# A change to a kernel

A Trainium2 kernel in raw Bass. Each change is traced through the code before it is run; then its result is given, and at the end why.

## The inputs

From the reference program:

~~~python
kernel_name = 'mk_perceiver_d4_seqx_r4_7c42d2'
~~~

The reference program's inputs, by name, type and shape:

~~~text
x: float32 [16, 64, 256]
ctx_512: float32 [16, 1601, 128]
L0_xattn_ln1_g: float32 [256]
L0_xattn_ln1_b: float32 [256]
L0_xattn_ln2_g: float32 [256]
L0_xattn_ln2_b: float32 [256]
L0_xattn_a1_wq: float32 [16, 256, 32]
L0_xattn_a1_wk: float32 [16, 256, 32]
L0_xattn_a1_wv: float32 [16, 256, 32]
L0_xattn_a1_li1_w: float32 [512, 256]
L0_xattn_a1_li1_b: float32 [256]
L0_xattn_a1_lnx_g: float32 [256]
L0_xattn_a1_lnx_b: float32 [256]
L0_xattn_a1_lny_g: float32 [256]
L0_xattn_a1_lny_b: float32 [256]
L0_xattn_a1_ln3_g: float32 [256]
L0_xattn_a1_ln3_b: float32 [256]
L0_xattn_a1_li2_w: float32 [256, 1024]
L0_xattn_a1_li2_b: float32 [1024]
L0_xattn_a1_li3_w: float32 [1024, 256]
L0_xattn_a1_li3_b: float32 [256]
L0_xattn_a2_wq: float32 [16, 256, 32]
L0_xattn_a2_wk: float32 [16, 128, 32]
L0_xattn_a2_wv: float32 [16, 128, 32]
L0_xattn_a2_li1_w: float32 [512, 256]
L0_xattn_a2_li1_b: float32 [256]
L0_xattn_a2_lnx_g: float32 [256]
L0_xattn_a2_lnx_b: float32 [256]
L0_xattn_a2_lny_g: float32 [128]
L0_xattn_a2_lny_b: float32 [128]
L0_xattn_a2_ln3_g: float32 [256]
L0_xattn_a2_ln3_b: float32 [256]
L0_xattn_a2_li2_w: float32 [256, 1024]
L0_xattn_a2_li2_b: float32 [1024]
L0_xattn_a2_li3_w: float32 [1024, 256]
L0_xattn_a2_li3_b: float32 [256]
L0_attn_Wq: float32 [256, 256]
L0_attn_Wk: float32 [256, 256]
L0_attn_Wv: float32 [256, 256]
L0_attn_Wo: float32 [256, 256]
L0_attn_lq1: float32 [16]
L0_attn_lk1: float32 [16]
L0_attn_lq2: float32 [16]
L0_attn_lk2: float32 [16]
L0_attn_ln_g: float32 [32]
L0_attn_ln_b: float32 [32]
L0_ffn_router_W: float32 [256, 8]
L0_ffn_router_b: float32 [8]
L0_ffn_ln_g: float32 [8, 256]
L0_ffn_ln_b: float32 [8, 256]
L0_ffn_W1: float32 [8, 256, 1024]
L0_ffn_b1: float32 [8, 1024]
L0_ffn_W2: float32 [8, 1024, 256]
L0_ffn_b2: float32 [8, 256]
L1_xattn_Wq: float32 [256, 256]
L1_xattn_bq: float32 [256]
L1_xattn_Wk: float32 [128, 256]
L1_xattn_bk: float32 [256]
L1_xattn_Wv: float32 [128, 256]
L1_xattn_bv: float32 [256]
L1_xattn_Wo: float32 [256, 256]
L1_xattn_bo: float32 [256]
L1_attn_norm_w: float32 [256]
L1_attn_norm_b: float32 [256]
L1_attn_W_in: float32 [256, 512]
L1_attn_W_gate: float32 [256, 512]
L1_attn_W_dt: float32 [512, 512]
L1_attn_b_dt: float32 [512]
L1_attn_W_B: float32 [512, 16]
L1_attn_W_C: float32 [512, 16]
L1_attn_A_log: float32 [512, 16]
L1_attn_W_out: float32 [512, 256]
L1_ffn_router_w: float32 [8, 256]
L1_ffn_w1_w: float32 [8, 1024, 256]
L1_ffn_w1_b: float32 [8, 1024]
L1_ffn_w2_w: float32 [8, 256, 1024]
L1_ffn_w2_b: float32 [8, 256]
L1_ffn_wg_w: float32 [8, 1024, 256]
L1_ffn_wg_b: float32 [8, 1024]
L2_xattn_Wq: float32 [256, 256]
L2_xattn_bq: float32 [256]
L2_xattn_Wk: float32 [128, 256]
L2_xattn_bk: float32 [256]
L2_xattn_Wv: float32 [128, 256]
L2_xattn_bv: float32 [256]
L2_attn_key_w: float32 [256, 256]
L2_attn_key_b: float32 [256]
L2_attn_vq_w: float32 [512, 256]
L2_attn_out_w: float32 [256, 256]
L2_attn_out_b: float32 [256]
L2_ffn_W_gate: float32 [256, 8]
L2_ffn_W1: float32 [8, 256, 1024]
L2_ffn_b1: float32 [8, 1024]
L2_ffn_W2: float32 [8, 1024, 256]
L2_ffn_b2: float32 [8, 256]
L3_xattn_Wq: float32 [256, 256]
L3_xattn_Wkv: float32 [512, 128]
L3_xattn_Wo: float32 [256, 256]
L3_attn_ln_gamma: float32 [256]
L3_attn_ln_beta: float32 [256]
L3_attn_w_qkv: float32 [256, 3072]
L3_attn_w_out: float32 [1024, 256]
L3_attn_b_out: float32 [256]
L3_ffn_router_prob: float32 [4, 512, 4]
L3_ffn_norm_w: float32 [256]
L3_ffn_norm_b: float32 [256]
L3_ffn_q_w: float32 [256, 256]
L3_ffn_q_b: float32 [256]
L3_ffn_k_w: float32 [256, 256]
L3_ffn_k_b: float32 [256]
L3_ffn_v_w: float32 [256, 256]
L3_ffn_v_b: float32 [256]
L3_ffn_o_w: float32 [256, 256]
L3_ffn_o_b: float32 [256]
~~~

## The kernel

This version passes the check below. Parts that the changes do not touch are left out, as marked.

~~~python
from contextlib import ExitStack
import concourse.bass as bass
from concourse import mybir
LAYERS = (0, 1, 2, 3, 4, 5, 6, 7, 8, 9, 10, 11)
F32 = mybir.dt.float32
F32R = mybir.dt.float32r
U32 = mybir.dt.uint32
ALU = mybir.AluOpType
ACT = mybir.ActivationFunctionType
AX_X = mybir.AxisListType.X
P = 128
BATCH, SEQ, DIM = 16, 64, 256
TOKENS = BATCH * SEQ
TILES = TOKENS // P
HALVES = TOKENS // 512
DC = DIM // P
KEYS, CDIM = 1601, 128
KT = -(-KEYS // P)
# ... lines 19 to 21 left out
BANKS = 8
# ... lines 23 to 25 left out
        self.sem = sem
        self.past = 0
    def at(self, n):
        return n + self.past
    def passed(self, n):
        self.past += n
class Core:
# ... lines 33 to 36 left out
        self.PS = hold.enter_context(nc.psum_tensor("PS", [P, BANKS, 512], F32))
        self.X = self.sb(hold, "residual", [P, TILES, DIM])
        self.ident = self.sb(hold, "ident", [P, P])
        self.ones_row = self.sb(hold, "ones_row", [1, P])
    def sb(self, own, name, shape, dtype=F32):
        self.serial += 1
        return own.enter_context(self.nc.sbuf_tensor(f"{name}_{self.serial}", shape, dtype))
    def semaphores(self, name, n):
        return [self.semaphore(f"{name}_{u}") for u in range(n)]
    def semaphore(self, name):
        if name not in self.known:
            self.known[name] = Count(self.hold.enter_context(self.nc.semaphore(name)))
        return self.known[name]
class Weights(dict):
    loads = ()
def weights(core, own, pre="", **shapes):
# ... lines 53 to 55 left out
    for name, shape in shapes.items():
# ... lines 57 to 68 left out
        def _(sp):
            for dst, src, landed in loads:
                sp.dma_start(dst, src).then_inc(landed.sem, 16)
# ... lines 72 to 74 left out
def normalize(core, src, dst, gain=None, shift=None, loads=(), clear=None, turned=None):
    nc, PS = core.nc, core.PS
    step, var_ready, dev_ready = core.semaphore("norm_step"), core.semaphore("variance_ready"), core.semaphore("deviation_ready")
    cleared, stats_done, inverted = core.semaphore("zero_ready"), core.semaphore("norm_stats"), core.semaphore("deviation_inverted")
    tile_halves = [range(h * TILES // HALVES, (h + 1) * TILES // HALVES) for h in range(HALVES)]
    ready, by_act, by_dve = core.semaphore("fill_ready"), core.semaphore("fill_taken_act"), core.semaphore("fill_taken_dve")
    fills = 0
    if turned is not None:
        to, to_gain, to_shift = turned
# ... lines 84 to 90 left out
    with ExitStack() as own:
# ... lines 92 to 95 left out
        with nc.Block() as block:
# ... lines 97 to 99 left out
                def _(pool):
                    nc.gpsimd.memset(clear[:], 0.0).then_inc(cleared.sem, 1)
                    pool.wait_ge(cleared.sem, cleared.at(1))
            @block.vector
            def _(dve):
# ... lines 105 to 115 left out
                for h, tiles in enumerate(tile_halves):
                    at = slice(tiles[0], tiles[-1] + 1)
                    dve.wait_ge(dev_ready.sem, dev_ready.at(h + 1))
                    nc.vector.reciprocal(rstd[:, at], rstd[:, at]).then_inc(inverted.sem, 1)
                    dve.wait_ge(inverted.sem, inverted.at(h + 1))
                    for t in tiles:
                        if gain is None:
                            nc.vector.tensor_scalar(dst[:, t, :], src[:, t, :], moments[:, t, 0:1], rstd[:, t:t + 1],
                                                    ALU.subtract, ALU.mult).then_inc(step.sem, 1)
                        else:
                            nc.vector.scalar_tensor_tensor(dst[:, t, :], src[:, t, :], moments[:, t, 0:1], gain[:],
                                                           ALU.subtract, ALU.mult).then_inc(step.sem, 1)
# ... lines 128 to 154 left out
            def _(act):
# ... lines 156 to 162 left out
                for f in act_fills:
                    c, out, bank = place(f)
                    act.wait_ge(ready.sem, ready.at(f + 1))
                    nc.scalar.activation(out, bank, ACT.Identity,
                                         bias=0.0 if to_gain is None else to_shift[:, c:c + 1],
                                         scale=1.0 if to_gain is None else to_gain[:, c:c + 1]).then_inc(by_act.sem, 1)
# ... lines 169 to 179 left out
    def _(act):
        wait_weights(core, act)
        for f in range(0, fills, 2):
            act.wait_ge(ready.sem, ready.at(f + 1))
            act_op(f).then_inc(by_act.sem, 1)
    @block.vector
    def _(dve):
        wait_weights(core, dve)
        for f in range(1, fills, 2):
            dve.wait_ge(ready.sem, ready.at(f + 1))
            dve_op(f).then_inc(by_dve.sem, 1)
# ... lines 191 to 194 left out
def turn(core, src, chunks, dst, gain=None, shift=None):
    nc, PS = core.nc, core.PS
    ready, by_act, by_dve = core.semaphore("fill_ready"), core.semaphore("fill_taken_act"), core.semaphore("fill_taken_dve")
# ... lines 198 to 201 left out
    def act_op(f):
        c, out, bank = place(f)
        return nc.scalar.activation(out, bank, ACT.Identity,
                                    bias=0.0 if shift is None else shift[:, c:c + 1],
                                    scale=1.0 if gain is None else gain[:, c:c + 1])
    def dve_op(f):
        c, out, bank = place(f)
# ... lines 209 to 212 left out
    with nc.Block() as block:
        @block.tensor
        def _(pe):
            for f in range(fills):
                c, half = f // HALVES, f % HALVES
                wait_bank(pe, f, by_act, by_dve)
                for j in range(4):
                    last = nc.tensor.transpose(PS[:, f % BANKS, j * P:(j + 1) * P],
                                               src[:, half * 4 + j, c * P:(c + 1) * P], core.ident[:])
                last.then_inc(ready.sem, 1)
# ... lines 223 to 226 left out
def linear_turned(core, src, w, dst, bias=None, func=ACT.Identity, rows=P, stores=()):
    nc, PS = core.nc, core.PS
    ready, by_act, by_dve = core.semaphore("fill_ready"), core.semaphore("fill_taken_act"), core.semaphore("fill_taken_dve")
    kc = src.shape[1]
    fills = dst.shape[1] * HALVES
# ... lines 232 to 236 left out
        m, out, bank = place(f)
        return nc.scalar.activation(out, bank, func, bias=0.0 if bias is None else bias[:, m:m + 1])
    def dve_op(f):
        m, out, bank = place(f)
# ... lines 241 to 263 left out
            def _(act):
                wait_weights(core, act)
                for f in range(fills):
                    act.wait_ge(ready.sem, ready.at(f + 1))
                    act_op(f).then_inc(by_act.sem, 1)
# ... lines 269 to 274 left out
def linear_rows(core, src, w, dst, bias=None, base=None):
    nc, PS = core.nc, core.PS
    ready, taken = core.semaphore("rows_ready"), core.semaphore("rows_taken")
    kc, n_all = src.shape[1], dst.shape[2]
    cuts = [(n, min(512, n_all - n)) for n in range(0, n_all, 512)]
    fills = [(t, n, k) for t in range(TILES) for n, k in cuts]
    with nc.Block() as block:
# ... lines 282 to 292 left out
                                            start=(c == 0 and bias is None), stop=(c == kc - 1))
                last.then_inc(ready.sem, 1)
        @block.vector
        def _(dve):
            for f, (t, n, k) in enumerate(fills):
                dve.wait_ge(ready.sem, ready.at(f + 1))
                if base is None:
                    ins = nc.vector.tensor_copy(dst[:, t, n:n + k], PS[:, f % BANKS, 0:k])
                else:
                    ins = nc.vector.tensor_tensor(dst[:, t, n:n + k], PS[:, f % BANKS, 0:k], base[:, t, n:n + k],
                                                  ALU.add)
                ins.then_inc(taken.sem, 1)
    ready.passed(len(fills))
    taken.passed(len(fills))
def vector_steps(core, steps):
    nc, step = core.nc, core.semaphore("vector_step")
    with nc.Block() as block:
        @block.vector
        def _(dve):
            wait_weights(core, dve)
            for n, run in enumerate(steps):
                if n:
                    dve.wait_ge(step.sem, step.at(n))
                run().then_inc(step.sem, 1)
    step.passed(len(steps))
def add(core, dst, a, b):
# ... lines 319 to 485 stand in the diff
    stored.passed(16 * len(pairs))
    if pairs:
        @block.sync
        def _(sp):
            for dst, src in pairs:
                sp.dma_start(dst, src).then_inc(stored.sem, 16)
            sp.wait_ge(stored.sem, whole)
def store(core, pairs):
    with core.nc.Block() as block:
        start_stores(core, block, pairs)
PRODUCTS = ((0, 0), (0, 1), (1, 0))
class ContextRoom:
    def __init__(self, core, own, y_bufs, chunks, blocks, spare=()):
        self.y = [core.sb(own, "context_rows", [P, KT, CDIM]) for _ in range(y_bufs - len(spare))] + list(spare)
        self.landed = core.semaphores("context_landed", y_bufs)
        self.blocks = blocks
        self.q_tile = core.sb(own, "q_tile", [P, 2, chunks, blocks * SEQ])
        self.loads = [load for slot in range(y_bufs) for load in self.rows(core, slot, slot)]
    def rows(self, core, b, slot):
        context, t = core.dram["ctx_512"], self.y[slot]
        return [(t[:, 0:KT - 1, :], context[bass.ds(b, 1), 0:(KT - 1) * P, :].rearrange("a (k p) c -> p (a k) c", p=P),
                 self.landed[slot]),
                (t[0:KLAST, KT - 1, :], context[bass.ds(b, 1), (KT - 1) * P:KEYS, :].rearrange("a p c -> p (a c)"),
                 self.landed[slot])]
def context_attention(core, room, qT, queries, q_fills, q_cols, norm, gain, wv_of, sums, pairs, heads_in, per_group, unroll,
                      scale, d_out):
    nc, PS = core.nc, core.PS
    y, y_bufs, y_landed, q_tile, blocks = room.y, len(room.y), room.landed, room.q_tile, room.blocks
# ... lines 514 to 517 left out
    q_staged = core.semaphores("tile_staged", 2)
    s_ready, m_ready, e_done = core.semaphore("scores_ready"), core.semaphore("max_ready"), core.semaphore("exps_ready")
    turned, t_act, t_dve = core.semaphore("squares_turned"), core.semaphore("lead_taken"), core.semaphore("rest_taken")
    y_lead, y_split, y_begun = core.semaphore("context_lead"), core.semaphore("context_split"), core.semaphore("split_begun")
    o_ready, o_taken = core.semaphore("weighted_ready"), core.semaphore("weighted_taken")
    f_ready, f_taken, step = core.semaphore("out_ready"), core.semaphore("out_taken"), core.semaphore("softmax_step")
    sum_done, inv_done = core.semaphore("row_sum_ready"), core.semaphore("row_scale_ready")
    turns = BATCH // unroll
    steps_all = BATCH * pairs
    per_turn = unroll * pairs
    groups_all = steps_all // per_group
    groups_batch = pairs // per_group
    groups = unroll * groups_batch
    wide = per_group * P
    even = KEYS + KEYS % 2
    halves = (slice(0, 1024), slice(1024, KEYS))
    ahead = q_fills + 4
    per_step = ahead // pairs
    ring = 2 if per_step == 1 else 3
    kept = 2 if per_step == 1 else 4
    parts = [list(range(KT))[KT * n // per_group:KT * (n + 1) // per_group] for n in range(per_group)]
    S = PS[:, 0:4, :].rearrange("p b n -> p (b n)")
    O_ps = PS[:, 7, 0:wide]
# ... lines 541 to 544 left out
    with ExitStack() as own:
        yp = [core.sb(own, "context_part", [P, kept, KT, CDIM], F32R) for _ in range(2)]
        yT = [core.sb(own, "context_turned", [P, 2, even], F32R) for _ in range(2)]
        qs = [core.sb(own, "queries", [P, 2, pairs * P], F32R) for _ in range(2)]
        probs = core.sb(own, "probs", [P, 2, KEYS])
        probsT = [core.sb(own, "probs_turned", [P, 2, KT, wide], F32R) for _ in range(2)]
        OT = core.sb(own, "weighted", [P, 2, wide])
# ... lines 552 to 556 left out
        top = core.sb(own, "row_max", [P, 2, 2])
        bias = core.sb(own, "minus_max", [P, 2])
        total = core.sb(own, "row_sum", [P, per_turn, 2])
        warm = core.sb(own, "warm", [1, 1])
        inverse = core.sb(own, "row_scale", [P, 4, per_group])
        def brings(it, local):
            return not (isinstance(it, int) and it == turns - 1 and local >= per_turn - pairs)
        def fill_number(it, local, at):
            n = it * per_turn + local
            if isinstance(n, int) and n == 0:
                return ahead + at - 2
            missing = max(0, local - (per_turn - pairs)) if isinstance(it, int) and it == turns - 1 else 0
# ... lines 569 to 573 left out
        def place(it, local, at):
            return fill_number(it if isinstance(it, int) else 2, local, at) % ring
# ... lines 576 to 617 left out
        def act_bring(act, e, b, number, bank):
            (lead, _), fill, factor = brought(e, b, bank)
            act.wait_ge(turned.sem, turned.at(number + 1))
            if factor is None:
                nc.scalar.copy(lead, fill).then_inc(t_act.sem, 1)
            else:
                nc.scalar.activation(lead, fill, ACT.Identity, scale=factor[:, 0:1]).then_inc(t_act.sem, 1)
        def dve_bring(dve, e, b, number, bank):
            (lead, rest), fill, factor = brought(e, b, bank)
            dve.wait_ge(t_act.sem, t_act.at(number + 1))
            if factor is None:
                nc.vector.tensor_tensor(rest, fill, lead, ALU.subtract).then_inc(t_dve.sem, 1)
            else:
                nc.vector.scalar_tensor_tensor(rest, fill, factor[:, 0:1], lead, ALU.mult,
                                               ALU.subtract).then_inc(t_dve.sem, 1)
# ... lines 633 to 642 left out
        def pe_scores(pe, it, local, first):
# ... lines 644 to 647 left out
            for half in range(2):
# ... lines 649 to 657 left out
                last.then_inc(s_ready.sem, 1)
# ... lines 659 to 667 left out
        def pe_weighted(pe, it, local, blocks):
# ... lines 669 to 672 left out
            if blocks[0] == 0:
                pe.wait_ge(t_dve.sem, t_dve.at(turn_number(it, local - 1, 3) + 3))
                pe.wait_ge(y_split.sem, y_split.at(it * unroll + back // pairs + 1))
                pe.wait_ge(o_taken.sem, o_taken.at(it * groups + back // per_group + 1))
# ... lines 677 to 681 left out
            if blocks[-1] == KT - 1:
                last.then_inc(o_ready.sem, 1)
        def pe_out(pe, it, local):
# ... lines 685 to 687 left out
            pe.wait_ge(o_taken.sem, o_taken.at(g + 2))
# ... lines 689 to 699 left out
        def act_turn(act, it, local, half):
            for j in (2 * half, 2 * half + 1):
                out, bank = turned_part(0, it, local, j)
                act.wait_ge(turned.sem, turned.at(turn_number(it, local, j) + 1))
                nc.scalar.copy(out, bank).then_inc(t_act.sem, 1)
        def act_exp(act, it, local, half):
# ... lines 706 to 708 left out
            nc.scalar.activation(probs[:, local % 2, cols], S[:, cols], ACT.Exp, bias=bias[:, local % 2:local % 2 + 1],
                                 scale=scale, accum_out=total[:, local, half:half + 1]).then_inc(e_done.sem, 1)
# ... lines 711 to 717 left out
        def dve_stats(dve, b, part):
            slot, n = landed_slot(b), b[0] * unroll + b[1]
            ks = stats_parts[part]
# ... lines 721 to 843 left out
        def split_rows(pool, it, u):
            b, slot, v = (it, u), landed_slot((it, u)), u % kept
            cuts = ((slice(0, P), slice(0, KT - 1)), (slice(0, KLAST), slice(KT - 1, KT)))
            if norm:
# ... lines 848 to 851 left out
                wide = [(y[slot][r, k, :], moments[r, k, 0:1], rstd[r, k].unsqueeze(2), [r.stop, k.stop - k.start, CDIM])
# ... lines 853 to 867 left out
            for n, (r, k) in enumerate(cuts):
                ins = nc.gpsimd.tensor_tensor(yp[1][r, v, k, :], y[slot][r, k, :], yp[0][r, v, k, :], ALU.subtract)
# ... lines 870 to 883 left out
            def _(pool):
                for u in range(unroll):
                    split_rows(pool, 0, u)
                with pool.Fori(1, turns) as it:
                    for u in range(unroll):
                        split_rows(pool, it, u)
            @block.tensor
            def _(pe):
                wait_weights(core, pe)
                run(pe, pe_step, pe_bring)
            @block.scalar
            def _(act):
                wait_weights(core, act)
                nc.scalar.activation(warm[:], core.ident[0:1, 0:1], ACT.Exp)
                run(act, act_step, act_bring)
# ... lines 899 to 944 left out
def turn_sums(core, sums, pairs, d, dst, shift, loads=()):
    nc, PS = core.nc, core.PS
    ready, by_act, by_dve = core.semaphore("fill_ready"), core.semaphore("fill_taken_act"), core.semaphore("fill_taken_dve")
    chunks = pairs * d // P
    flat = sums[:].rearrange("p b h d -> p b (h d)")
# ... lines 950 to 954 left out
        bank = PS[:, f % BANKS, :].rearrange("p (b a s) -> p b a s", b=4, a=2)[:, :, half, :]
# ... lines 956 to 970 left out
        def _(act):
            wait_weights(core, act)
            for f in range(0, fills, 2):
                act.wait_ge(ready.sem, ready.at(f + 1))
                for half in range(2):
                    out, bank, bias = place(f, half)
                    nc.scalar.activation(out, bank, ACT.Identity, bias=bias).then_inc(by_act.sem, 1)
        @block.vector
        def _(dve):
            wait_weights(core, dve)
            for f in range(1, fills, 2):
                dve.wait_ge(ready.sem, ready.at(f + 1))
                for half in range(2):
                    out, bank, bias = place(f, half)
                    nc.vector.tensor_scalar(out, bank, bias, None, ALU.add).then_inc(by_dve.sem, 1)
    for s in (ready, by_act, by_dve):
        s.passed(fills)
def mlp(core, pre, rows, extra=[]):
# ... lines 989 to 995 left out
        normalize(core, rows, hat, loads=w.loads + extra, turned=(hatT, w["ln3_g"], w["ln3_b"]))
        linear_turned(core, hatT, w["li2_w"], inner, w["li2_b"], ACT.Gelu)
        linear_rows(core, inner, w["li3_w"], rows, w["li3_b"], rows)
def l0_xattn(core):
    X, nc = core.X, core.nc
    with ExitStack() as layer:
# ... lines 1002 to 1006 left out
        for a, heads, d in (("a1", 16, 32), ("a2", 16, 32)):
            inner = heads * d
            pre = f"L0_xattn_{a}_"
            with ExitStack() as own:
# ... lines 1011 to 1019 left out
                if a == "a1":
                    R = core.sb(own, "r", [P, TILES, DIM])
                    with ExitStack() as work:
                        hat = core.sb(work, "hat", [P, TILES, DIM])
                        normT = core.sb(work, "norm_turned", [P, DC, TOKENS])
                        qT = core.sb(work, "qT", [P, inner // P, TOKENS])
                        kT = core.sb(work, "kT", [P, inner // P, TOKENS])
# ... lines 1027 to 1041 left out
                        sums = core.sb(work, "sums", [P, BATCH, heads // 2, d])
                        vb = core.sb(work, "v_bias", [P, inner // P])
                        wv = core.sb(work, "wv_scaled", [P, inner])
                        qT = core.sb(work, "qT", [P, inner // P, TOKENS])
# ... lines 1046 to 1070 left out
    nc, PS = core.nc, core.PS
    ready, step = core.semaphore("rows_ready"), core.semaphore("vector_step")
# ... lines 1073 to 1075 left out
        def _(pe):
            wait_weights(core, pe)
            for k in range(chunks):
                last = nc.tensor.matmul(PS[:, k, 0:1], wv[:, 0, k * P:(k + 1) * P], shift[:, 0:1], start=True, stop=True)
            last.then_inc(ready.sem, 1)
        @block.vector
        def _(dve):
            wait_weights(core, dve)
            nc.vector.tensor_scalar(scaled[:], wv[:, 0, :], gain[:, 0:1], None, ALU.mult).then_inc(step.sem, 1)
            dve.wait_ge(ready.sem, ready.at(1))
            nc.vector.tensor_copy(bias[:], PS[:, 0:chunks, 0]).then_inc(step.sem, 1)
# ... lines 1087 to 1090 left out
    heads, d, dv, pad = 8, 16, 32, 32
# ... lines 1092 to 1097 left out
        qT = core.sb(own, "qT", [P, 4, TOKENS])
        kT = core.sb(own, "kT", [P, 4, TOKENS])
        V = core.sb(own, "v", [P, TILES, DIM])
        O = core.sb(own, "o", [P, TILES, DIM])
        lam = core.sb(own, "lam", [P, 4])
        normalize(core, X, U, loads=w.loads, turned=(uT, None, None))
# ... lines 1104 to 1117 left out
        rows = TILES * heads
# ... lines 1119 to 1140 left out
    nc, step = core.nc, core.semaphore("scalar_step")
    with nc.Block() as block:
        @block.scalar
        def _(act):
            wait_weights(core, act)
            run().then_inc(step.sem, 1)
    step.passed(1)
def top_two(core, own, scores, iota):
    nc, step = core.nc, core.semaphore("vector_step")
# ... lines 1150 to 1174 left out
def gate_bias(core, gates, b2, acc, bank, xT=None):
    nc, PS = core.nc, core.PS
    ready, taken, rows_ready, rows_taken = (core.semaphore("fill_ready"), core.semaphore("fill_taken_act"),
                                            core.semaphore("rows_ready"), core.semaphore("rows_taken"))
    up_lead, w_lead = core.semaphore("up_weight_lead"), core.semaphore("weight_lead")
# ... lines 1180 to 1194 left out
            def _(pool):
                for n, k in enumerate(bank.up_names):
                    pool.wait_ge(up_lead.sem, up_lead.at(n + 1))
                    bank.rest(nc.gpsimd, k)
# ... lines 1199 to 1228 left out
    def __init__(self, core, own, w1, w2, b1, wm=None, bm=None, gain=None, shift=None):
        self.core, self.source = core, {"up": w1, "down": w2}
# ... lines 1231 to 1234 left out
        self.parts = {k: [core.sb(own, "part_" + k, sizes[k], F32R) for _ in range(2)] for k in self.source}
# ... lines 1236 to 1241 left out
        def vectors(name, v, more=0):
# ... lines 1243 to 1256 left out
def experts(core, bank, xT, gates, acc, func):
    nc, PS = core.nc, core.PS
    FC = 4 * DC
    mult, affine = bank.bm is not None, bank.gain is not None
    b1s, bms, gs, ss = bank.b1, bank.bm, bank.gain, bank.shift
    up_names, h, split = bank.up_names, bank.h, bank.split
    begun, act_begun, w_lead = core.semaphore("split_begun"), core.semaphore("hidden_begun"), core.semaphore("weight_lead")
# ... lines 1264 to 1282 left out
            def _(sp):
                with sp.Fori(1, EXPERTS) as e:
                    for k in bank.source:
                        sp.wait_ge(split[k].sem, split[k].at(e))
                        bank.load(sp, k, e)
# ... lines 1288 to 1433 left out
    def __init__(self, core, own, pre, up, down, b1, second=None, b_second=None, gain=None, shift=None):
# ... lines 1435 to 1438 left out
        self.columns = {k: d[pre + n] for k, n in (("up", b1), ("second", b_second), ("gain", gain), ("shift", shift)) if n is not None}
# ... lines 1440 to 1450 left out
def routed_experts(core, bank, rows, first, second, share, b2, iota, func, skip=None):
    nc, PS, X = core.nc, core.PS, core.X
# ... lines 1453 to 1455 left out
    mult, affine = "second" in bank.w, "gain" in bank.col
    up_names = ("up", "second") if mult else ("up",)
    x_bank, y_bank, small_bank = 4, 5, 7
    step, ones_made, counted, prefix = (core.semaphore("vector_step"), core.semaphore("ones_made"), core.semaphore("counted"),
                                        core.semaphore("prefix_ready"))
# ... lines 1461 to 1470 left out
    y_ready, y_moved, summed = core.semaphore("down_ready"), core.semaphore("down_taken"), core.semaphore("gathered_added")
# ... lines 1472 to 1475 left out
        both = core.sb(own, "both", [P, TILES, EXPERTS])
# ... lines 1477 to 1479 left out
        more = core.sb(own, "more_tiles", [P, EXPERTS, EXPERTS])
# ... lines 1481 to 1483 left out
        pos = core.sb(own, "positions", [P, TILES, EXPERTS])
# ... lines 1485 to 1500 left out
        flat = lambda t: t[:].rearrange("p a b -> p (a b)")
# ... lines 1502 to 1543 left out
                def then(ins):
                    done[0] += 1
                    ins.then_inc(step.sem, 1)
                    dve.wait_ge(step.sem, step.at(done[0]))
# ... lines 1548 to 1740 left out
        bank = RoutedExperts(core, own, "L0_ffn_", "W1", "W2", "b1", gain="ln_g", shift="ln_b")
# ... lines 1742 to 1764 left out
        bank = RoutedExperts(core, own, "L1_ffn_", "wg_w", "w2_w", "wg_b", "w1_w", "w1_b")
        bank.filled.passed(bank.fills)
        U = core.sb(own, "u", [P, TILES, DIM])
        probs = core.sb(own, "probs", [P, TILES, EXPERTS])
        top = core.sb(own, "top", [P, TILES])
# ... lines 1770 to 1779 left out
    wide = lambda a: a[:].unsqueeze(2).broadcast_to([P, TILES, EXPERTS])
# ... lines 1781 to 1794 left out
        bank = Experts(core, own, d["L2_ffn_W1"], d["L2_ffn_W2"], d["L2_ffn_b1"])
# ... lines 1796 to 1801 left out
        top = core.sb(own, "top", [P, TILES])
        normalize(core, X, U, loads=w.loads + bank.loads, turned=(uT, None, None))
# ... lines 1804 to 1859 left out
    nc, PS = core.nc, core.PS
# ... lines 1861 to 1863 left out
    ident, mask = core.ident, made.head_mask
# ... lines 1865 to 1887 left out
        def _(act):
            act.wait_ge(constants_made.sem, constants_made.at(2 * DC + 2 if biased else 1))
            for f in range(fills):
                c, out, bank = place(f, 0)
                act.wait_ge(ready.sem, ready.at(f + 1))
                nc.scalar.activation(out, bank, ACT.Identity, bias=made.bq[:, c, 0:1] if biased else 0.0,
                                     scale=mask[:, 0:1]).then_inc(by_act.sem, 1)
# ... lines 1895 to 1948 left out
    nc, PS = core.nc, core.PS
    heads, d, groups = 16, 16, 4
    wide = d + 1
    keys_of = [min(P, KEYS - k * P) for k in range(KT)]
    turns = (KT + 1) // 2
    total = BATCH * turns
# ... lines 1955 to 1959 left out
    s_ready, max_done = core.semaphore("scores_ready"), core.semaphore("block_max_ready")
    top_ready, m_ready = core.semaphore("max_ready"), core.semaphore("shift_ready")
    side_ready, side_act, side_dve = core.semaphore("side_ready"), core.semaphore("side_taken_act"), core.semaphore("side_taken_dve")
    av_done, o_taken = core.semaphore("weighted_ready"), core.semaphore("weighted_taken")
    norm_done = core.semaphore("out_taken")
    filled, cleared, inverted = core.semaphore("constants_ready"), core.semaphore("wo_cleared"), core.semaphore("row_scale_ready")
# ... lines 1966 to 2016 left out
        kT = core.sb(own, "keys_turned", [P, 2, DC, KEYS])
        V = core.sb(own, "values", [P, 2, KT, heads, wide])
        probs = core.sb(own, "probs_turned", [P, ring, groups, 2, DC, P])
        part = core.sb(own, "block_max", [P, 2, DC, groups, 4])
        M = core.sb(own, "row_max", [P, groups, 32])
        shift = core.sb(own, "minus_max", [P, 2, DC, P], F32R)
        ones = core.sb(own, "ones_wide", [P, P], F32R)
        O = core.sb(own, "weighted", [P, 2, 4 * SEQ])
        inverse = core.sb(own, "row_scale", [P, 2, 4 * SEQ])
# ... lines 2026 to 2048 left out
            def _(pool):
                nc.gpsimd.memset(wo[:], 0.0).then_inc(cleared.sem, 1)
                nc.gpsimd.memset(M[:], 0.0).then_inc(filled.sem, 1)
                nc.gpsimd.memset(ones[:].bitcast(F32), 1.0).then_inc(filled.sem, 1)
                nc.gpsimd.memset(V[:, :, :, :, d:wide], 1.0).then_inc(filled.sem, 1)
# ... lines 2054 to 2097 left out
                            last = nc.tensor.matmul(PS[:, bank_of("scores", t + s_lead, i), n * cols:(n + 1) * cols], Q[rows, c, b, :],
                                                    kT[rows, b % 2, c, lo:lo + cols], start=True, stop=True)
# ... lines 2100 to 2108 left out
                        nc.tensor.matmul(PS[:, bank_of("turned", t, i), 0:many * 2 * P].rearrange("p (k s) -> p k s", k=many), ones[rows, :],
                                         shift[rows, b % 2].rearrange("p c s -> p (c s)").unsqueeze(1).broadcast_to([32, many, 2 * P]),
                                         start=True, stop=False, skip_group_check=True)
# ... lines 2112 to 2330 left out
            def _(sp):
                for i in range(slots, TILES):
                    sp.wait_ge(o_ready.sem, o_ready.at(i - slots + 1))
                    for dst, src, there in room.loads_of(core, i):
                        sp.dma_start(dst, src).then_inc(there.sem, 16)
            @block.gpsimd
            def _(pool):
                wait_weights(core, pool)
                nc.gpsimd.tensor_tensor(X[:], X[:], bv[:].unsqueeze(1).broadcast_to([P, TILES, DIM]), ALU.add).then_inc(biased.sem, 1)
# ... lines 2340 to 2535 left out
        def _(sp):
            sp.wait_ge(bc_taken.sem, bc_taken.at(bc_fills))
            sp.dma_start(core.dram["bc_turned"], bcT[:, 0, :]).then_inc(bc_stored.sem, 16)
            sp.wait_ge(bc_stored.sem, bc_stored.at(16))
# ... lines 2540 to 2565 left out
        def _(dve):
            for f in range(bc_fills):
                dve.wait_ge(ready.sem, ready.at(f + 1))
                nc.vector.tensor_copy(bcT[:, 0, cols(f)], PS[0:n_bc, f, :]).then_inc(bc_taken.sem, 1)
            dve.wait_ge(soft.sem, soft.at(4))
            for n, run in enumerate(steps):
                if n:
                    dve.wait_ge(step.sem, step.at(n))
                run().then_inc(step.sem, 1)
# ... lines 2575 to 2619 left out
            def _(act):
                nc.scalar.activation(warm[:], core.ident[0:1, 0:1], ACT.Exp)
                for n, (h, s, c) in enumerate(items):
                    if n >= 2:
                        act.wait_ge(h_ready.sem, h_ready.at(n - 1))
                    nc.scalar.activation(decay_bank(n), dt[:, c, cols(h)], ACT.Exp,
                                         scale=A[:, c, s:s + 1]).then_inc(decay_ready.sem, 1)
# ... lines 2627 to 2682 left out
            def _(pe):
                for n, (h, s, c) in enumerate(items):
                    pe.wait_ge(*taken(n))
                    if h and s == 0 and c == 0:
                        pe.wait_ge(y_taken.sem, y_taken.at(h))
                    nc.tensor.matmul(PS[:, c, :], core.ident[:], prod[:, n % prod_ring, :], start=(s == 0),
                                     stop=(s == states - 1)).then_inc(summed.sem, 1)
# ... lines 2690 to 2753 left out
            def _(sp):
                for e in range(d):
                    u = e % rows_ring
                    if e >= rows_ring:
                        sp.wait_ge(h_ready.sem, h_ready.at((e - rows_ring + 1) * DC))
                    for h in range(per):
                        sp.dma_start(Vb[h * d:(h + 1) * d, :, u, :],
                                     vrows[h, e:e + 1].broadcast_to([d, DC, TOKENS])).then_inc(landed[u].sem, 16)
            @block.scalar
            def _(act):
                for c in range(DC):
                    nc.scalar.copy(keep(c), kT[:, c, :]).then_inc(k_moved.sem, 1)
                for n, to in enumerate((q_sum, cum_sum)):
                    for f in range(fills):
                        act.wait_ge(sums_ready.sem, sums_ready.at(n * fills + f + 1))
                        nc.scalar.copy(to[:, f // HALVES, f % HALVES * 512:(f % HALVES + 1) * 512],
                                       PS[:, f, :]).then_inc(sums_taken.sem, 1)
# ... lines 2771 to 2881 left out
            def _(act):
                for f in range(fills):
                    act.wait_ge(ready.sem, ready.at(f + 1))
                    nc.scalar.copy(x_of(f), PS[:, f % ring, :]).then_inc(copied.sem, 1)
            @block.gpsimd
            def _(pool):
                wait_weights(core, pool)
                for f in range(fills):
                    pool.wait_ge(swapped.sem, swapped.at(f + 1))
                    x = by_batch(x_of(f))
                    nc.gpsimd.tensor_tensor(x, x, wide(cos), ALU.mult).then_inc(cos_done.sem, 1)
# ... lines 2893 to 2974 left out
            def _(dve):
                nc.vector.memset(core.ones_row[:], 1.0).then_inc(first.sem, 1)
                wait_weights(core, dve)
            @block.tensor
            def _(pe):
                wait_weights(core, pe)
            @block.scalar
            def _(act):
                wait_weights(core, act)
# ... lines 2984 to 3128 left out
~~~

## The check

Each version is built for the chip and then run in the instruction-level simulator with its race detector on. The run must end, and the outputs must be finite and agree with the reference within bounds. A version can fail by a data race, a semaphore race, a deadlock, NaN or inf, wrong values, a read of memory that it has not written, or a refusal by the build. The simulator fills memory that was never written with NaN and refuses most reads of bytes that still belong to an earlier tile.

## Change 1, to the kernel above

~~~diff
--- before.py
+++ after.py
@@ -319,167 +319,176 @@
     vector_steps(core, [lambda: core.nc.vector.tensor_tensor(dst[:], a[:], b[:], ALU.add)])
 def self_attention(core, qT, kT, V, O, heads, d, dv, scale, mask=None, minus_lam=None):
     nc, PS = core.nc, core.PS
-    qc = qT.shape[1]
     groups = P // d
-    per = heads // groups
+    pairs = heads // 2
+    deep = pairs // groups
+    per_fill = 4
+    tfills = pairs // per_fill
     diff = minus_lam is not None
-    og = groups // 2 if diff else groups
-    squares = og * per
-    tfills = squares // 4
-    qk_staged, v_staged = core.semaphores("qk_staged", 2), core.semaphores("v_staged", 2)
+    t_bank, o_bank = 4, 6
+    sum_bank, sum_col = (2, 0) if d == 64 else (o_bank, 448)
     s_ready, shifted = core.semaphore("scores_ready"), core.semaphore("scores_shifted")
-    exps, probs = core.semaphore("exps_ready"), core.semaphore("squares_ready")
+    exps, summed, masked = core.semaphore("exps_ready"), core.semaphore("row_sums_ready"), core.semaphore("exps_masked")
+    moved, inverted = core.semaphore("row_sums_moved"), core.semaphore("row_scale_ready")
     turned, t_act = core.semaphore("squares_turned"), core.semaphore("squares_taken_act")
-    o_ready, o_taken, step = core.semaphore("out_ready"), core.semaphore("out_taken"), core.semaphore("softmax_step")
-    begun = core.semaphore("scores_begun")
-    steps = 4 + (1 if diff else 0) + (1 if mask is not None else 0)
-    def head_of(pos):
-        g, k = pos // per, pos % per
-        return k * og + g
+    o_ready, o_taken = core.semaphore("out_ready"), core.semaphore("out_taken")
+    topped, signed, scaled = core.semaphore("row_max_ready"), core.semaphore("row_scale_signed"), core.semaphore("out_scaled")
+    tokens = lambda i, y: slice(i * P + y * SEQ, i * P + (y + 1) * SEQ)
     with ExitStack() as own:
-        qs = core.sb(own, "q_tile", [P, 2, qc, P])
-        ks = core.sb(own, "k_tile", [P, 2, qc, P])
-        vs = core.sb(own, "v_tile", [P, 2, V.shape[2]])
-        E = core.sb(own, "exps", [P, groups, per, SEQ])
-        squares_sb = core.sb(own, "squares", [P, og, per, P])
-        turned_sb = core.sb(own, "squares_turned", [P, squares, P])
-        top = core.sb(own, "row_max", [P, groups, per])
-        total = core.sb(own, "row_sum", [P, groups, per])
+        E = core.sb(own, "exps", [P, 2, groups, deep, 2, SEQ])
+        kept = core.sb(own, "exps_masked", [P, 2, groups, deep, 2, SEQ]) if mask is not None else E
+        ET = core.sb(own, "exps_turned", [P, 2, pairs, P])
+        top = core.sb(own, "row_max", [P, groups, deep, 2])
+        total = core.sb(own, "row_sum", [P, 2, groups, deep, 2])
+        inverse = core.sb(own, "row_scale", [P, 2, heads])
+        parts = core.sb(own, "out_parts", [P, heads, dv]) if diff else None
         warm = core.sb(own, "warm", [1, 1])
-        S = PS[:, 0:groups, 0:per * SEQ].rearrange("p g (k t) -> p g k t", t=SEQ)
-        flat = squares_sb[:].rearrange("p g k s -> p (g k) s")
-        O_ps = PS[:, 6:8, :].rearrange("p b n -> p (b n)")
-        wide = squares * dv
+        S = PS[:, 0:groups, 0:deep * P].rearrange("p g (k y t) -> p g k y t", y=2, t=SEQ)
+        def over_keys(x):
+            return x.unsqueeze(4).broadcast_to([P, groups, deep, 2, SEQ])
         with nc.Block() as block:
-            @block.sync
-            def _(sp):
-                def load_qk(i, u):
-                    sp.dma_start(qs[:, u], qT[:, :, bass.ds(i * P, P)]).then_inc(qk_staged[u].sem, 16)
-                    sp.dma_start(ks[:, u], kT[:, :, bass.ds(i * P, P)]).then_inc(qk_staged[u].sem, 16)
-                def load_v(i, u):
-                    sp.dma_start(vs[:, u], V[:, bass.ds(i, 1), :].rearrange("p a n -> p (a n)")).then_inc(v_staged[u].sem, 16)
-                for u in range(2):
-                    load_qk(u, u)
-                    load_v(u, u)
-                with sp.Fori(1, TILES // 2) as it:
-                    for u in range(2):
-                        i = it * 2 + u
-                        sp.wait_ge(s_ready.sem, s_ready.at(i - 1))
-                        load_qk(i, u)
-                        sp.wait_ge(o_ready.sem, o_ready.at(i - 1))
-                        load_v(i, u)
             @block.tensor
             def _(pe):
-                def scores(i, pair, u):
-                    pe.wait_ge(qk_staged[u].sem, qk_staged[u].at(pair * 32 + 32))
-                    if not (isinstance(i, int) and i == 0):
+                def scores(i):
+                    if i:
                         pe.wait_ge(shifted.sem, shifted.at(i))
-                    if d == 64:
-                        pe.sem_inc(begun.sem, 1)
-                    for h in range(heads):
-                        g, k = h % groups, h // groups
-                        for b in range(2):
-                            last = nc.tensor.matmul(PS[b * SEQ:(b + 1) * SEQ, g, k * SEQ:(k + 1) * SEQ],
-                                                    qs[g * d:(g + 1) * d, u, k, b * SEQ:(b + 1) * SEQ],
-                                                    ks[g * d:(g + 1) * d, u, k, b * SEQ:(b + 1) * SEQ],
-                                                    start=True, stop=True)
+                    for j0 in range(0, pairs, groups):
+                        for turn in range(2):
+                            for y in range(2):
+                                for g in range(groups):
+                                    x = g % 2
+                                    j = j0 + (g // 2 + (groups // 2) * ((x + turn) % 2) if groups == 4 else (x + turn) % 2)
+                                    k = (2 * j + x) // groups
+                                    rows = slice(g * d, (g + 1) * d)
+                                    at = (j // groups) * P + y * SEQ
+                                    last = nc.tensor.matmul(PS[x * SEQ:(x + 1) * SEQ, j % groups, at:at + SEQ],
+                                                            qT[rows, k, tokens(i, y)], kT[rows, k, tokens(i, y)],
+                                                            start=True, stop=True)
                     last.then_inc(s_ready.sem, 1)
-                def output(i, pair, u):
-                    pe.wait_ge(probs.sem, probs.at(i * 2 + 2))
-                    for j in range(tfills):
-                        pe.wait_ge(t_act.sem, t_act.at(i * tfills + j + 1))
-                        for m in range(4):
-                            last = nc.tensor.transpose(PS[:, 4 + j % 2, m * P:(m + 1) * P], flat[:, 4 * j + m, :],
-                                                       core.ident[:])
-                        last.then_inc(turned.sem, 1)
-                    pe.wait_ge(v_staged[u].sem, v_staged[u].at(pair * 16 + 16))
-                    pe.wait_ge(t_act.sem, t_act.at(i * tfills + tfills + 2))
-                    pe.wait_ge(o_taken.sem, o_taken.at(i + 1))
-                    for pos in range(squares):
-                        h = head_of(pos)
-                        last = nc.tensor.matmul(O_ps[:, h * dv:(h + 1) * dv], turned_sb[:, pos, :],
-                                                vs[:, u, h * dv:(h + 1) * dv], start=True, stop=True)
-                    last.then_inc(o_ready.sem, 1)
-                scores(0, 0, 0)
-                with pe.Fori(0, TILES // 2 - 1) as it:
-                    scores(it * 2 + 1, it, 1)
-                    output(it * 2, it, 0)
-                    scores(it * 2 + 2, it + 1, 0)
-                    output(it * 2 + 1, it, 1)
-                scores(TILES - 1, TILES // 2 - 1, 1)
-                output(TILES - 2, TILES // 2 - 1, 0)
-                output(TILES - 1, TILES // 2 - 1, 1)
+                def sums(i):
+                    pe.wait_ge(summed.sem, summed.at(i + 1))
+                    if i:
+                        pe.wait_ge(inverted.sem, inverted.at(i))
+                    for x, y in ((0, 0), (1, 1), (0, 1), (1, 0)):
+                        rows = slice(x * SEQ, (x + 1) * SEQ)
+                        out = PS[y * SEQ:(y + 1) * SEQ, sum_bank + x, sum_col:sum_col + pairs].rearrange("p (g k) -> p g k", k=deep)
+                        last = nc.tensor.matmul(out, core.ident[rows, rows], total[rows, i % 2, :, :, y], start=True, stop=True)
+                    last.then_inc(moved.sem, 1)
+                def turn_exps(i, f):
+                    n = i * tfills + f
+                    if mask is None:
+                        pe.wait_ge(exps.sem, exps.at(i + 1))
+                    else:
+                        pe.wait_ge(masked.sem, masked.at(i * deep + (f + 1) * deep // tfills))
+                    if n >= 2:
+                        pe.wait_ge(t_act.sem, t_act.at(n - 1))
+                    for m in range(per_fill):
+                        j = f * per_fill + m
+                        last = nc.tensor.transpose(PS[:, t_bank + n % 2, m * P:(m + 1) * P],
+                                                   kept[:, i % 2, j % groups, j // groups].rearrange("p y t -> p (y t)"), core.ident[:])
+                    last.then_inc(turned.sem, 1)
+                def output(i, f):
+                    pe.wait_ge(t_act.sem, t_act.at(i * tfills + f + 1))
+                    if i and f == 0:
+                        pe.wait_ge(o_taken.sem, o_taken.at(2 * i))
+                    for j0 in range(f * per_fill, (f + 1) * per_fill, 2):
+                        for turn in range(2):
+                            for x in range(2):
+                                for y in range(2):
+                                    j = j0 + (y + turn) % 2
+                                    rows = slice(y * SEQ, (y + 1) * SEQ)
+                                    at = (j // 2 * 2 + x) * dv
+                                    h = j if diff else 2 * j + x
+                                    last = nc.tensor.matmul(PS[rows, o_bank + j % 2, at:at + dv], ET[rows, i % 2, j, x * SEQ:(x + 1) * SEQ],
+                                                            V[rows, i, h * dv:(h + 1) * dv], start=True, stop=True)
+                    if f == tfills - 1:
+                        last.then_inc(o_ready.sem, 1)
+                scores(0)
+                for i in range(TILES):
+                    if i + 1 < TILES:
+                        scores(i + 1)
+                    for f in range(tfills):
+                        turn_exps(i, f)
+                    sums(i)
+                    for f in range(tfills):
+                        output(i, f)
             @block.vector
             def _(dve):
                 def softmax(i):
-                    later = not (isinstance(i, int) and i == 0)
-                    done = [0]
-                    def then(ins):
-                        done[0] += 1
-                        ins.then_inc(step.sem, 1)
-                        dve.wait_ge(step.sem, step.at(i * steps + 1 + done[0]))
                     dve.wait_ge(s_ready.sem, s_ready.at(i + 1))
-                    then(nc.vector.tensor_reduce(top[:], S, AX_X, ALU.max))
-                    if later:
-                        dve.wait_ge(probs.sem, probs.at(i * 2))
-                    nc.vector.tensor_tensor(E[:], S, top[:].unsqueeze(3).broadcast_to([P, groups, per, SEQ]),
-                                            ALU.subtract).then_inc(shifted.sem, 1)
+                    nc.vector.tensor_reduce(top[:], S, AX_X, ALU.max).then_inc(topped.sem, 1)
+                    dve.wait_ge(topped.sem, topped.at(i + 1))
+                    if i >= 2:
+                        dve.wait_ge(turned.sem, turned.at((i - 1) * tfills))
+                    nc.vector.tensor_tensor(E[:, i % 2], S, over_keys(top[:]), ALU.subtract).then_inc(shifted.sem, 1)
                     dve.wait_ge(exps.sem, exps.at(i + 1))
-                    then(nc.vector.tensor_reduce(total[:], E[:], AX_X, ALU.add))
-                    then(nc.vector.reciprocal(total[:], total[:]))
+                    if i >= 2:
+                        dve.wait_ge(moved.sem, moved.at(i - 1))
+                    nc.vector.tensor_reduce(total[:, i % 2], E[:, i % 2], AX_X, ALU.add).then_inc(summed.sem, 1)
+                def take(i):
+                    u = i % 2
+                    dve.wait_ge(moved.sem, moved.at(i + 1))
+                    nc.vector.reciprocal(inverse[:, u].rearrange("p (k g x) -> p x g k", g=groups, x=2),
+                                         PS[:, sum_bank:sum_bank + 2, sum_col:sum_col + pairs].rearrange("p x (g k) -> p x g k", k=deep)
+                                         ).then_inc(inverted.sem, 1)
+                    dve.wait_ge(inverted.sem, inverted.at(i + 1))
                     if diff:
-                        odd = total[:, 1::2, :]
-                        then(nc.vector.tensor_scalar(odd, odd, minus_lam, None, ALU.mult))
-                    then(nc.vector.tensor_tensor(E[:], E[:], total[:].unsqueeze(3).broadcast_to([P, groups, per, SEQ]),
-                                                 ALU.mult))
-                    if mask is not None:
-                        Ef = E[:].rearrange("p g k t -> p (g k) t")
-                        then(nc.vector.tensor_tensor(Ef, Ef, mask[:].unsqueeze(1).broadcast_to([P, heads, SEQ]), ALU.mult))
-                    if later:
-                        dve.wait_ge(turned.sem, turned.at(i * tfills))
+                        odd = inverse[:, u, 1::2]
+                        nc.vector.tensor_scalar(odd, odd, minus_lam, None, ALU.mult).then_inc(signed.sem, 1)
+                        dve.wait_ge(signed.sem, signed.at(i + 1))
+                    dve.wait_ge(o_ready.sem, o_ready.at(i + 1))
+                    to = parts[:] if diff else O[:, i, :].rearrange("p (h n) -> p h n", n=dv)
                     for b in range(2):
-                        rows = slice(b * SEQ, (b + 1) * SEQ)
-                        out = squares_sb[rows, :, :, b * SEQ:(b + 1) * SEQ]
-                        if diff:
-                            ins = nc.vector.tensor_tensor(out, E[rows, 0::2], E[rows, 1::2], ALU.add)
-                        else:
-                            ins = nc.vector.tensor_copy(out, E[rows])
-                        ins.then_inc(probs.sem, 1)
-                def take(i):
-                    dve.wait_ge(o_ready.sem, o_ready.at(i + 1))
-                    nc.vector.tensor_copy(O[:, bass.ds(i, 1), :].rearrange("p a n -> p (a n)"),
-                                          O_ps[:, 0:wide]).then_inc(o_taken.sem, 1)
-                nc.vector.memset(squares_sb[:], 0.0).then_inc(step.sem, 1)
-                dve.wait_ge(step.sem, step.at(1))
-                dve.sem_inc(o_taken.sem, 1)
-                softmax(0)
-                with dve.Fori(1, TILES) as i:
+                        by_bank = lambda a: a.rearrange("p (q b x) n -> p b q x n", b=2, x=2)[:, b]
+                        scale_of = inverse[:, u].rearrange("p (q b x) -> p b q x", b=2, x=2)[:, b]
+                        nc.vector.tensor_tensor(by_bank(to), PS[:, o_bank + b, 0:pairs * dv].rearrange("p (q x n) -> p q x n", x=2, n=dv),
+                                                scale_of.unsqueeze(3).broadcast_to([P, pairs // 2, 2, dv]), ALU.mult).then_inc(o_taken.sem, 1)
+                    if diff:
+                        dve.wait_ge(o_taken.sem, o_taken.at(2 * i + 2))
+                        nc.vector.tensor_tensor(O[:, i, :].rearrange("p (j n) -> p j n", n=dv), parts[:, 0::2], parts[:, 1::2],
+                                                ALU.add).then_inc(scaled.sem, 1)
+                        dve.wait_ge(scaled.sem, scaled.at(i + 1))
+                for i in range(TILES):
                     softmax(i)
-                    take(i - 1)
+                    if i:
+                        take(i - 1)
                 take(TILES - 1)
+            if mask is not None:
+                @block.gpsimd
+                def _(pool):
+                    for i in range(TILES):
+                        pool.wait_ge(exps.sem, exps.at(i + 1))
+                        if i >= 2:
+                            pool.wait_ge(turned.sem, turned.at((i - 1) * tfills))
+                        for k in range(deep):
+                            nc.gpsimd.tensor_tensor(kept[:, i % 2, :, k], E[:, i % 2, :, k],
+                                                    mask[:].unsqueeze(1).unsqueeze(1).broadcast_to([P, groups, 2, SEQ]),
+                                                    ALU.mult).then_inc(masked.sem, 1)
             @block.scalar
             def _(act):
+                def take_turned(i, f):
+                    n = i * tfills + f
+                    act.wait_ge(turned.sem, turned.at(n + 1))
+                    if i >= 2 and f == 0:
+                        act.wait_ge(o_ready.sem, o_ready.at(i - 1))
+                    nc.scalar.copy(ET[:, i % 2, f * per_fill:(f + 1) * per_fill, :].rearrange("p m s -> p (m s)"),
+                                   PS[:, t_bank + n % 2, :]).then_inc(t_act.sem, 1)
                 nc.scalar.activation(warm[:], core.ident[0:1, 0:1], ACT.Exp)
-                act.sem_inc(t_act.sem, 2)
-                with act.Fori(0, TILES) as i:
+                for i in range(TILES):
                     act.wait_ge(shifted.sem, shifted.at(i + 1))
-                    nc.scalar.activation(E[:], E[:], ACT.Exp, scale=scale).then_inc(exps.sem, 1)
-                    for j in range(tfills):
-                        act.wait_ge(turned.sem, turned.at(i * tfills + j + 1))
-                        nc.scalar.copy(turned_sb[:, 4 * j:4 * j + 4, :].rearrange("p m s -> p (m s)"),
-                                       PS[:, 4 + j % 2, :]).then_inc(t_act.sem, 1)
-    for u in range(2):
-        qk_staged[u].passed(32 * TILES // 2)
-        v_staged[u].passed(16 * TILES // 2)
-    for s in (s_ready, shifted, exps, o_ready):
+                    nc.scalar.activation(E[:, i % 2], E[:, i % 2], ACT.Exp, scale=scale).then_inc(exps.sem, 1)
+                    for f in range(tfills):
+                        take_turned(i, f)
+    for s in (s_ready, shifted, exps, summed, moved, inverted, o_ready, topped):
         s.passed(TILES)
-    o_taken.passed(TILES + 1)
-    probs.passed(2 * TILES)
-    if d == 64:
-        begun.passed(TILES)
+    o_taken.passed(2 * TILES)
     turned.passed(tfills * TILES)
-    t_act.passed(tfills * TILES + 2)
-    step.passed(steps * TILES + 1)
+    t_act.passed(tfills * TILES)
+    if diff:
+        signed.passed(TILES)
+        scaled.passed(TILES)
+    if mask is not None:
+        masked.passed(deep * TILES)
 def start_stores(core, block, pairs):
     stored = core.semaphore("stored")
     whole = stored.at(16 * len(pairs))
~~~

### Trace

1. The hunk, in order.
 - Setup: `pairs`, `deep`, `tfills = pairs // 4`, `t_bank, o_bank = 4, 6`, and `sum_bank, sum_col`, which is `(2, 0)` for d = 64 and `(6, 448)` otherwise. The staging semaphores go; `summed`, `masked`, `moved`, `inverted`, `topped`, `signed` and `scaled` arrive.
 - Buffers: the q/k/v staging tiles and `squares_sb` go. `E`, `total`, `inverse` and `ET` get two slots; `parts` serves the diff case and `kept` the mask case.
 - Sync block: removed with its DMAs and waits.
 - Tensor: `scores` (banks 0..groups-1), `sums` (`sum_bank`, `sum_bank + 1`), `turn_exps` (banks 4, 5), `output` (banks 6, 7).
 - Vector: `softmax`, and `take`, which now reads the sum columns and the O banks and scales while evacuating.
 - GpSimd: new mask multiply in SBUF.
 - Scalar: exp and evacuation of the transposes.
 - Tail: `passed` counts.

2. Shapes. For heads 16 and d 32, used by the a1/a2 layer: groups 4, pairs 8, deep 2, tfills 2. S takes banks 0-3, columns 0:256. With dv 32, O takes `pairs * dv` = 256 columns of each of banks 6 and 7. The sums take columns 448:456 of banks 6 and 7. No bytes overlap.

3. Does the score mapping reach every head? For groups 4, `j = j0 + g//2 + 2*((x+turn)%2)`, so 2j+x = 2*j0 + g + 0 or 4, which is g modulo 4. With j0 = 0, g = 1, turn 0: x = 1, j = 2, head 5, k = 1, rows 32:64, bank 2, partitions 64:128. Turn 1 gives j = 0, head 1, bank 0. Each x meets j0..j0+3 once. For groups 2, g = x and both j values are met. The old placement, head h in chunk h//groups and row group h%groups, is kept.

4. Can two row tiles meet in one bank and quadrant? Bank 0 lower half always comes from g = 0 and its upper half from g = 1; bank 1 from g = 2 and 3; banks 2 and 3 repeat this. In `output`, row tile y writes partitions y*64.. only. In `sums`, (0,1) and (1,0) cross: row tile 0 writes bank 6 partitions 64:128. The first four output matmuls go to bank 6 lower and bank 7 upper, where the row tile agrees with that of (0,0) and (1,1); bank 6 upper is reached only in turn 1, four matmuls later. The Trainium skill's tensor page says matmuls start and end in program order, so overlap there is unlikely. No certain fault.

5. Values. The transpose of [(x s), (y t)] gives ET[(y t), (x s)]. `output` contracts rows y with `V[rows, i, h*dv..]`, landing on token partitions y*64+s. Column (j//2*2+x)*dv in bank j%2 is read as (q, x, n), and head 4q+2b+x matches `(q b x)`. Inverse index k*2*groups + 2g + x is 2j+x. For diff, odd entries get `minus_lam`, V uses j, and `parts[0::2] + parts[1::2]` restores the difference. The mask still comes after the unmasked total. Values close.

6. SBUF reuse.
 - At i = 2, E[0] is rewritten after `turned.at(tfills)`, so the transposes of tile 0 are done; under a mask these waited for `masked`, so GpSimd's reads are finished too. The earlier reduce is covered because `take(0)` waited `moved.at(1)`, behind `summed`.
 - `total[0]` waits `moved.at(1)`. `ET[0]` waits `o_ready.at(1)`.
 - `top` is rewritten after s_ready(i+1), whose scores waited shifted(i).
 - `inverse[u]` at take(2) waits moved(3), behind output(1), which waited `o_taken.at(2)`.
 - `parts` has the `scaled` wait.
 All close.

7. Deadlock? PE: scores(0), scores(1) after shifted 1, turn_exps(0), sums(0) after summed 1, output(0), scores(2) after shifted 2. DVE: softmax(0), softmax(1), take(0). ACT: exp(0), both copies, exp(1). sums(1) needs summed 2 and inverted 1, and take(0) needs only moved 1 and o_ready 1. In a middle trip i = 4, sums needs inverted 4 from take(3), whose inputs were produced in trip 3. The last take needs moved 8 and o_ready 8. No cycle. Counts at the end: turned 16, t_act 16, o_taken 16, masked 16, matching `passed`.

8. PSUM banks 0-5. scores(i) overwrites S after `shifted.at(i)`, and both DVE reads of S come before that increment completes. Transposes n and n-2 share a bank, and n waits `t_act.at(n - 1)`. Ordered.

9. PSUM banks 6 and 7, d 32. Does anything hold PE away from these banks while DVE reads the sums? `sums(0)` ends with `last.then_inc(moved.sem, 1)`. DVE then passes `moved.at(1)` and runs `reciprocal` from `PS[:, 6:8, 448:456]`. PE goes straight to `output(0, 0)`, whose only wait for i = 0 is `t_act.at(1)`; it writes banks 6 and 7, columns 0:256, all partitions. No `inverted` wait stands between. In later trips the wait is `o_taken.at(2 * i)`, which belongs to take(i-1), not to the reciprocal of take(i). The two engines are unordered in the same bank and the same quadrants.

10. A second place: `sums(1)` waits `summed.at(2)` and `inverted.at(1)`. take(0) raises inverted 1 and only afterwards reads `PS[:, o_bank + b, 0:256]` in two `tensor_tensor` instructions. At that moment PE may write columns 448:456 of banks 6 and 7. `o_taken.at(2)` is awaited only afterwards, in `output(1, 0)`.
 The Trainium skill's PSUM page states that a TensorE write and a VectorE read in one bank and quadrant collide even at disjoint columns, and that a guard must be by bank. Byte disjointness closes nothing. At d 64 the sums use banks 2 and 3, outside S (0, 1) and O, so that case is free of it.

11. Operand forms. The subtraction has four free dims (groups, deep, 2, SEQ), though each operand folds to three or fewer: S to [groups, 256], top to [16, 64 broadcast], E to one run. Whether the builder folds them is not visible. GpSimd reads and writes SBUF only, with three free dims. The matmuls start at 0/32/64/96 with outputs at 0 or 64. `tensor_tensor` in take has one PSUM input. Nothing printed is illegal.

12. Weighing. Mapping, counts and SBUF reuse hold. What does not hold is banks 6 and 7 at d 32: `reciprocal` against `output(i, ...)`, met first at tile 0, and the O evacuation of tile i-1 against `sums(i)`. No semaphore orders either pair. The remaining doubt is whether the detector counts disjoint columns of one bank. The forecast is a PSUM bank conflict in the d = 32 self attention.

Verdict before the run: it fails with a data race (chance of passing: 40 in 100).

### Result

The version failed with a data race.

~~~text
PsumBankConflict: PSUM bank conflict (core 0): PE WRITE(PS) and the earlier PE WRITE(PS) both use PSUM bank 7, partitions 0-31, and nothing orders them: the earlier instruction is PE instruction #156 and engine PE is only synchronized with PE instructions through #148. PSUM collision: two Tensor Engine matmuls from different row tiles (stationary operands at SBUF partitions 64 and 0, tiling mode 64x64) write the same PSUM bank quadrant (partitions 0-63 and 0-63) without ordering. The PE array runs different row tiles of one tiling mode concurrently; on trn2 this is NRT error 1004 (PSUM_COLLISION) at 4 or more fp32 columns per matmul and silently wrong sums at 1-2 columns.
Prior Instruction I-609 :  PE Matmult out=[dt.float32@PS_set+4032:[[4096, 64], [1, 8]]] in=[dt.float32@row_sum_42_set+2048:[[32, 64], [2, 8]], dt.float32@ident_2_set+8256:[[128, 64], [1, 64]]] start_tensor_calc=True stop_tensor_calc=True tile_size=(64, 64) tile_position=(64, 0)  update:S[row_sums_moved]++1
Current Instruction I-615 :  PE Matmult out=[dt.float32@PS_set+3584:[[4096, 64], [1, 32]]] in=[dt.float32@v_32_set+64:[[4096, 64], [1, 32]], dt.float32@exps_turned_40_set+128:[[2048, 64], [1, 64]]] start_tensor_calc=True stop_tensor_calc=True tile_size=(64, 64) tile_position=(0, 0) 
~~~

## Trying a fix

The message pairs two TensorE writes. I-609, PE instruction #156, is the (1, 0) matmul of `sums(0)`: row tile 64, PS column 4032 = 7*512 + 448, partitions 0-63. I-615 is `output(0, 0)` at turn 1, x = 0, y = 0, j = 1: row tile 0, column 3584, same quadrants. Only `t_act` is awaited between them. Step 4 saw this crossing and cleared it; order of start and end does not separate row tiles. The new `sum_bank` at d 32 set it off. One repair is to complete `sums(i)` before `output(i, 0)` and, by steps 9 and 10, hold each until DVE has read those banks. Waiting on `inverted.at(i + 1)` in `output` covers matmuls and reciprocal; `o_taken.at(2 * i)` belongs in `sums`, where it also covers `output(i - 1)`.

~~~diff
--- before.py
+++ after.py
@@ -369,5 +369,5 @@
                     pe.wait_ge(summed.sem, summed.at(i + 1))
                     if i:
-                        pe.wait_ge(inverted.sem, inverted.at(i))
+                        pe.wait_ge(o_taken.sem, o_taken.at(2 * i))
                     for x, y in ((0, 0), (1, 1), (0, 1), (1, 0)):
                         rows = slice(x * SEQ, (x + 1) * SEQ)
@@ -390,6 +390,6 @@
                 def output(i, f):
                     pe.wait_ge(t_act.sem, t_act.at(i * tfills + f + 1))
-                    if i and f == 0:
-                        pe.wait_ge(o_taken.sem, o_taken.at(2 * i))
+                    if f == 0:
+                        pe.wait_ge(inverted.sem, inverted.at(i + 1))
                     for j0 in range(f * per_fill, (f + 1) * per_fill, 2):
                         for turn in range(2):
~~~

Both directions between the sums and the O columns now pass through DVE, which closes the PE pair and both DVE pairs. Counts do not change. The new wait needs `softmax(i + 1)` before `take(i)`; its scores and transposes are issued before `sums(i)`, so no cycle appears. `inverse` reuse stays covered, since `sums(i + 2)` waits for both evacuations of tile i + 1. What remains is a hidden fault in an operand form or in the d = 64 case. Chance of passing: 85 in 100.

The patched version passed the check.

The run confirms that the two changed waits together remove the reported conflict at d = 32; it tests neither wait alone, and the patched version was not run on a chip. Of tile i + 1 only the scores are issued before `sums(i)`; the latest transposes that `softmax(i + 1)` depends on, through the copies ahead of its exp on ScalarE, are those of tile i, so there is still no cycle. It cures the fault and keeps the change. `output(i, 0)` gives up its overlap with the `reciprocal` of tile i, and with `softmax(i + 1)` where there is one, since DVE runs that before `take(i)`. At d 64, with sums in banks 2 and 3, that wait is not needed.

## Why change 1 failed

The deciding rule is in the message and on the PSUM skill page: different row tiles of one tiling mode may not write one bank and quadrant unordered, disjoint columns included. Before the change no matmul made row sums, and those into banks 6 and 7 contracted all 128 partitions behind `o_taken`.

A chip could be harmed: the writes are 8 and 32 columns wide, and that page measured error 1004 from 4 columns up.

The trace in hindsight. The forecast was right, but by a different pair from the reported one: steps 9 and 10 decided it, with PE against DVE. Step 4 is false in "overlap there is unlikely. No certain fault." It saw that (1, 0) crosses, but followed bank 6 only, while the reported pair meets in bank 7. The tensor page shows row tiles starting about 4 ns apart, so program order does not keep them apart. Step 12 inherits the omission: it lists only the two pairs of PE against DVE. Step 9 also misstates a range: `output(0, 0)` covers j 0 to 3 and writes columns 0:128 of banks 6 and 7, and `output(0, 1)` writes 128:256; its argument about the banks is unchanged. The pairs of steps 9 and 10 rest on the PSUM page and were not reported. The patched version orders both: `output(i, 0)` waits `inverted.at(i + 1)`, and `sums` waits `o_taken.at(2 * i)`, which also covers the wait removed from `output`. The result settles that disjoint columns count for two PE row tiles.

To carry over. When matmuls on row tiles are placed in spare columns of banks that other row-tiled matmuls write, list for each bank and quadrant the row tile of every writer, up to the next wait that covers the earlier write. List VectorE and ScalarE reads and writes of those banks and quadrants too; against a TensorE write in the same bank and quadrant they need an order whatever the row tile or the columns.
